# A change to a kernel

A Trainium2 kernel in raw Bass. Each change is traced through the code before it is run; then its result is given, and at the end why.

## The inputs

From the reference program:

~~~python
kernel_name = 'mk_decoder_preln_d1_seqx_r8_9a05ab'
~~~

The reference program's inputs, by name, type and shape:

~~~text
x: float32 [4, 256, 256]
ctx_512: float32 [4, 256, 64]
L0_attn_Wq: float32 [256, 1024]
L0_attn_Wk: float32 [256, 2048]
L0_attn_Wv: float32 [256, 2048]
L0_attn_Wb: float32 [256, 16]
L0_attn_Wa: float32 [256, 8]
L0_attn_A_log: float32 [8]
L0_attn_dt_bias: float32 [8]
L0_attn_conv_q_w: float32 [1024, 1, 4]
L0_attn_conv_k_w: float32 [2048, 1, 4]
L0_attn_conv_v_w: float32 [2048, 1, 4]
L0_attn_Wg: float32 [256, 1024]
L0_attn_norm_w: float32 [128]
L0_attn_Wo: float32 [1024, 256]
L0_xattn_Wq: float32 [64, 64]
L0_xattn_Wk: float32 [64, 64]
L0_xattn_gamma_raw: float32 []
L0_ffn_gate_w: float32 [8, 256]
L0_ffn_base_gate_up: float32 [256, 1408]
L0_ffn_base_down: float32 [704, 256]
L0_ffn_expert_gate_up: float32 [8, 256, 1408]
L0_ffn_expert_down: float32 [8, 704, 256]
~~~

## The kernel

This version passes the check below. Parts that the changes do not touch are left out, as marked.

~~~python
from contextlib import ExitStack
import numpy as np
import concourse.bass as bass
from concourse import mybir
F32 = mybir.dt.float32
ALU = mybir.AluOpType
ACT = mybir.ActivationFunctionType
P = 128
BATCH, SEQ, HID = 4, 256, 256
T = BATCH * SEQ
KT_H = HID // P
TT_N = T // P
HEADS, DH = 8, 128
STEPS = 64
CH = SEQ // STEPS
MU = 2 * STEPS
BC = BATCH * CH
# ... lines 18 to 30 left out
def mask_table():
# ... lines 32 to 52 left out
    return {k: v.astype(np.float32) for k, v in out.items()}
# ... lines 54 to 56 left out
for _name, _m in MASKS.items():
# ... lines 58 to 64 left out
        self.h, self.par, self.use = h, par, use
def run_heads(step):
    head = lambda h: Head(h, h % 2, h // 2) if 0 <= h < HEADS else None
    for s in range(HEADS + 3):
        step(head(s), head(s - 1), head(s - 2), head(s - 3))
def number(A, B, C, E):
    return A.h if A else B.h + 1 if B else C.h + 2 if C else E.h + 3
def four(kind):
    return [(kind, b) for b in range(BATCH)]
FIRST, BLOCKS_64, LAST = "first", "blocks of 64", "last"
FILL = {FIRST: {"B": [("pair", n) for n in range(BC // 2)]},
        1: {"E": [("out", 0)], "B": [("vtok", 0)]},
        2: {"B": [("vtok", 1)]},
        3: {"B": [("vtok", 2)]},
        4: {"E": [("out", 1)], "B": [("gate", 0)]},
        5: {"B": [("vtok", 3)]},
        6: {"B": [("kend", 0)]},
        7: {"E": [("out", 2)]},
        8: {"B": [("kend", 1)]},
        9: {"B": [("kend", 2), ("gate", 1)]},
        10: {"B": [("p32", 0), ("p32", 1)], "E": [("out", 3)]},
        11: {"B": [("t32", 0), ("t32", 1)]},
        BLOCKS_64: {"B": [("x32", 0), ("x32", 1)]},
        LAST: {"B": [("p64", 0), ("p64", 1), ("t64", 0), ("t64", 1)]}}
PLACES = [FIRST] + list(range(12)) + [BLOCKS_64, LAST]
LAG = {"A": 0, "B": 1, "C": 2, "E": 3}
# ... lines 91 to 97 stand in the diff
def order_table():
# ... lines 99 to 105 stand in the diff
    return out
ORDER = order_table()
AT_ORDER = list(ORDER)
PER_HEAD = {kind: sum(1 for k, h, _ in ORDER if k == kind and h == 0) for kind, _, _ in ORDER}
def bank_of(kind, h, n):
    return ORDER[kind, h, n] % B_BANKS
def attention(nc, ctx, t, dram):
    sb, sem = t["sb"], t["sem"]
# ... lines 114 to 134 left out
    wbuf = [sb(f"wbuf{i}", [P, KT_H, 5, DH]) for i in range(2)]
    wo = [sb(f"wo{i}", [P, HID]) for i in range(2)]
    wg = [sb(f"wg{i}", [P, KT_H, DH]) for i in range(2)]
    cwh = [sb(f"cwh{i}", [P, 5, CONV]) for i in range(2)]
    sh = [sb(f"sh{i}", [P, 4, BC]) for i in range(2)]
    kT = [sb(f"kT{i}", [P, BATCH, CH, MU]) for i in range(2)]
    qE = [sb(f"qE{i}", [P, BATCH, CH, STEPS]) for i in range(2)]
    vtok = [sb(f"vtok{i}", [P, BATCH, CH, DH]) for i in range(2)]
    mq = [sb(f"mq{i}", [P, BATCH, CH, STEPS]) for i in range(2)]
    gate = [sb(f"gate{i}", [P, T]) for i in range(2)]
    R = sb("R", [P, BATCH, DH])
    U = R
    S = sb("S", [P, BATCH, DH])
    oT = sb("oT", [P, BATCH, SEQ])
# ... lines 149 to 151 left out
    kend = sb("kend", [P, BATCH, CH - 1, DH])
# ... lines 153 to 168 left out
    aT = sb("aT", [P, BATCH, CH, MU])
    TT = [sb(f"TT{i}", [P, BATCH, CH, MU]) for i in range(2)]
# ... lines 171 to 179 left out
    bankA, bankB, bankN, bankC = t["banks"][0:2], t["banks"][2:5], t["banks"][5], t["banks"][6:8]
    zs = vraw[:, 0:BC // 2 * 24].rearrange("p (n c) -> p n c", c=24)
    zt = vraw[:, 512:512 + 384].rearrange("p (i n) -> p i n", i=3)
    flat = [w[:, :, :, :].rearrange("p b c n -> p (b c n)") for w in (kT[1], vtok[1], TT[1])]
# ... lines 184 to 191 left out
    zero = oT[:, 0, :]
# ... lines 193 to 255 left out
    osums_turned = sem("osums_turned")
    factor_done = sem("factor_done")
    qe_done = sem("qe_done")
    b_mm = sem("b_mm")
    at_done = sem("at_done")
    qk_used = sem("qk_used")
    kend_done = sem("kend_done")
    vtok_done = sem("vtok_done")
# ... lines 264 to 267 left out
    tt_done = sem("tt_done")
# ... lines 269 to 272 left out
    inv_step = sem("inv_step")
    inv_done = sem("inv_done")
    inv_out = sem("inv_out")
    x1_done = sem("x1_done")
    tt_in = sem("tt_in")
    tt_odd = sem("tt_odd")
    ks_mm = sem("ks_mm")
    r_done = sem("r_done")
    u_mm = sem("u_mm")
    u_done = sem("u_done")
    o_mm = sem("o_mm")
    o_done = sem("o_done")
    s_mm = sem("s_mm")
    s_done = sem("s_done")
    osq_done = sem("osq_done")
    oss_mm = sem("oss_mm")
    kt_copied = sem("kt_copied")
    og_step = sem("og_step")
# ... lines 291 to 296 left out
    raised = {"pe": [o_mm, oss_mm, u_mm], "dve": [acc_done, og_step], "act": [osq_done]}
# ... lines 298 to 300 left out
    left = {"pair": qk_used, "kend": kend_done, "vtok": vtok_done, "p32": p32_done, "t32": t32_done, "x32": x32_done,
            "p64": p64_done, "t64": tt_done, "out": acc_done, "gate": gate_done}
# ... lines 303 to 307 left out
    def item_done(eng, kind, h, n):
        eng.wait_ge(b_mm, ORDER[kind, h, n] + 1)
    def head_weights(i, h):
        w, j = (("Wq", 0), ("Wk", 0), ("Wk", 1), ("Wv", 0), ("Wv", 1))[i]
        return dram[w].rearrange("(k p) (j h n) -> p k j h n", p=P, n=DH, h=HEADS)[:, :, j, h, :]
    diag = a_blocks.rearrange("(n q r i) -> q r n i", n=BC, q=BLOCKS, r=NB)
# ... lines 314 to 319 stand in the diff
            sp.dma_start(acc[:, 2 * i:2 * i + 2, :], x_rows[:, 2 * i:2 * i + 2, :]).then_inc(x_in[i], 16)
        sp.dma_start(wab[:, :, 0:16], dram["Wb"].rearrange("(k p) n -> p k n", p=P)).then_inc(small_in, 16)
        sp.dma_start(wab[:, :, 16:24], dram["Wa"].rearrange("(k p) n -> p k n", p=P)).then_inc(small_in, 16)
        sp.dma_start(rows[:, 0, :], dram["A_log"].rearrange("(a n) -> a n", a=1).to_broadcast([P, HEADS])).then_inc(small_in, 16)
        sp.dma_start(rows[:, 1, :], dram["dt_bias"].rearrange("(a n) -> a n", a=1).to_broadcast([P, HEADS])).then_inc(small_in, 16)
        for i, (w, j) in enumerate((("cq", 0), ("ck", 0), ("ck", 1), ("cv", 0), ("cv", 1))):
# ... lines 326 to 332 left out
        sp.dma_start(gam[:, 0:1], dram["gamma"].rearrange("(a n) -> a n", a=1).to_broadcast([P, 1])).then_inc(mix_in, 16)
# ... lines 334 to 370 left out
        def rows_to(A_h, out, done):
            for i in range(2):
                src = halves[i][A_h * BC // 2:(A_h + 1) * BC // 2, :].rearrange("(a n) t -> a (n t)", a=1)
                sp.dma_start(out[:, i * BC // 2:(i + 1) * BC // 2, :].rearrange("p n t -> p (n t)"),
                             src.to_broadcast([P, BC // 2 * STEPS])).then_inc(done, 16)
# ... lines 376 to 379 left out
        def decay_rows(h):
            if h:
                sp.wait_ge(qe_done, 2 * h)
            rows_to(h, ex, ex_in)
        def scatter(B):
# ... lines 385 to 389 left out
            for q in (0, 2, 1, 3):
                rows_ = slice(q * NB, (q + 1) * NB)
                sp.dma_start(TT[B.par][rows_, :, :, rows_].rearrange("p b c n -> p (b c) n"),
                             back[q]).then_inc(tt_odd if q % 2 else tt_in, 16)
        def step(A, B, C, E):
            s = number(A, B, C, E)
# ... lines 396 to 403 left out
            if s == HEADS:
                sp.wait_ge(at_done, 8 * HEADS)
                sp.wait_ge(qk_used, 8 * HEADS)
                sp.wait_ge(qe_done, 2 * HEADS)
# ... lines 408 to 411 left out
            if A:
                if A.h >= 2:
                    sp.wait_ge(b_mm, ORDER["gate", A.h - 2, 1] + 1)
                sp.dma_start(wg[A.par][:, :, :], dram["Wg"].rearrange("(k p) (h n) -> h p k n", p=P, n=DH)[A.h]).then_inc(wg_in[A.par], 16)
# ... lines 416 to 435 left out
        run_heads(step)
    PROJ = [1, 2, 0, 3, 4]
    def context_products(pe, first, end):
        mm = nc.tensor.matmul
        if first == 0:
            pe.wait_ge(ctx_in, 48)
        for i in range(first, end):
            bank = bankC[i % 2]
# ... lines 444 to 448 left out
            elif i == 2:
                for k in range(2):
                    last = nc.tensor.transpose(bank[0:CTX, k * CTX:(k + 1) * CTX], wqk[:, k * CTX:(k + 1) * CTX], ident[0:CTX, 0:CTX])
            elif i < 7:
                pe.wait_ge(ctx_used, 3)
                w, half = (i - 3) // 2, (i - 3) % 2
                last = mm(bank[0:CTX, :], wqkT[:, w * CTX:(w + 1) * CTX], hT[:, half * 512:(half + 1) * 512], start=True, stop=True)
            else:
                pe.wait_ge(ctx_used, 7)
                for k in range(2):
                    n = 2 * (i - 7) + k
                    last = mm(bank[:, k * SEQ:(k + 1) * SEQ], qcT[:, n * P:(n + 1) * P],
                              kcT[:, n // 2 * SEQ:(n // 2 + 1) * SEQ], start=True, stop=True)
            last.then_inc(ctx_mm, 1)
    def context_copies(act, first, end):
        dst = [hT[:, 0:512], hT[:, 512:T], wqkT, qcT[:, 0:512], qcT[:, 512:T], kcT[:, 0:512], kcT[:, 512:T]] \
            + [simout[:, i * 512:(i + 1) * 512] for i in range(4)]
        for i, d in list(enumerate(dst))[first:end]:
            act.wait_ge(ctx_mm, i + 1)
            rows_, cols = d.shape[0], d.shape[1]
            nc.scalar.activation(d, bankC[i % 2][0:rows_, 0:cols], ACT.Copy).then_inc(ctx_used, 1)
    def tensor_program(pe):
        mm = nc.tensor.matmul
        raise_once(pe, "pe")
        pe.wait_ge(masks_in, 16)
        for n in range(4):
            pe.wait_ge(xn_done, 2 * n + 2)
            for k in range(4):
                tile, kt = 2 * n + k // 2, k % 2
                last = nc.tensor.transpose((bankB + [bankN])[n][:, k * P:(k + 1) * P], xn[:, tile, kt * P:(kt + 1) * P], ident)
            last.then_inc(xnt_mm, 1)
        def gate_logits():
            pe.wait_ge(small_in, 16 * 10)
            pe.wait_ge(xnt_done, 4)
            for n in range(BC // 2):
                for kt in range(KT_H):
                    for i, bc in enumerate((n, n + BC // 2)):
                        last = mm(bankN[i * STEPS:(i + 1) * STEPS, n * 24:(n + 1) * 24], xnT[:, kt, bc * STEPS:(bc + 1) * STEPS], wab[:, kt, :],
                                  start=kt == 0, stop=kt == 1)
            last.then_inc(z_mm, 1)
        def scalar_products():
            pe.wait_ge(g_done, 1)
            gf = g_sb[:, :, :].rearrange("p h n -> p (h n)")
            for i in range(2):
                half_ = slice(i * STEPS, (i + 1) * STEPS)
                mm(bankC[i][0:HEADS * BC // 2, 256:256 + STEPS], gf[half_, :],
                          mask("upto", i * STEPS, STEPS), start=True, stop=True)
            pe.wait_ge(beta_done, 1)
            for k in range(4):
                for i in range(2):
                    half_ = slice(i * STEPS, (i + 1) * STEPS)
                    out = bankC[i][:, k * 64:(k + 1) * 64]
                    if k < 3:
                        last = mm(out, mask(("cum", "rest", "ones")[k], i * STEPS, STEPS), gf[half_, :], start=True, stop=True)
                    else:
                        for j, m in enumerate(("even", "odd")):
                            last = mm(out, mask(m, i * STEPS, STEPS), beta_sb[half_, j, :, :].rearrange("p h n -> p (h n)"),
                                      start=j == 0, stop=j == 1)
            last.then_inc(scal_mm, 1)
        def proj(A, p):
# ... lines 509 to 515 left out
            for kt in range(KT_H):
                last = mm(bankA[p % 2][:, :], wbuf[A.par][:, kt, wblk, :], xnT[:, kt, (p % 2) * 512:(p % 2 + 1) * 512],
                          start=kt == 0, stop=kt == 1)
            last.then_inc(proj_done, 1)
        def gates(B, i, bank):
            if i == 0:
                pe.wait_ge(wg_in[B.par], 16 * (B.use + 1))
            for kt in range(KT_H):
                last = mm(bank[:, :], wg[B.par][:, kt, :], xnT[:, kt, i * 512:(i + 1) * 512], start=kt == 0, stop=kt == 1)
            return last
        def norm(A, i):
            pe.wait_ge(sq_done, 6 * A.h + i + 1)
            if i == 0 and A.h >= 3:
                pe.wait_ge(osums_turned, A.h - 2)
            elif i == 0 and A.h:
                pe.wait_ge(sums_done, 6 * A.h)
            elif i == 0:
# ... lines 533 to 536 left out
            for q in range(4):
                last = mm(bankN[32 * q:32 * q + 32, at:at + P], ones[:, 0:32],
                          sq[i % 2].rearrange("p (c t) -> p c t", t=P)[:, :, 32 * q:32 * q + 32], start=True, stop=True)
            last.then_inc(norm_mm, 1)
        def item(kind, n, X):
# ... lines 542 to 549 left out
            if kind in ("pair", "vtok", "kend"):
                b = n
                if b == 0 and kind != "kend":
                    pe.wait_ge(silu_done, 10 * h + {"pair": 6, "vtok": 10}[kind])
                if kind == "kend":
                    pe.wait_ge(kt_copied, 4 * h + 4)
                for c in range(2 if kind == "pair" else CH):
                    out = bank[:, c * P:(c + 1) * P]
                    if kind == "pair":
                        last = mm(bank[:, c * (MU + STEPS):(c + 1) * (MU + STEPS)], kraw[:, 2 * n + c, :], kq[:, 2 * n + c, :], start=True, stop=True)
                    elif kind == "kend":
                        last = nc.tensor.transpose(out, kT[par][:, c, n, :], ident)
                    else:
                        at = (b * CH + c) * MU
# ... lines 564 to 569 left out
            elif kind == "t32":
# ... lines 571 to 573 left out
            elif kind == "x32":
                pe.wait_ge(t32_done, 2 * h + n + 1)
            elif kind == "p64":
# ... lines 577 to 579 left out
            for k in range(BC // 2):
                m = n * (BC // 2) + k
                a_m, t_m = aT[:, m // CH, m % CH, :], TT[par][:, m // CH, m % CH, :]
                cols = slice(k * STEPS, (k + 1) * STEPS)
                if kind == "p32":
                    for g in range(2):
                        src, out = slice(2 * g * NB, (2 * g + 1) * NB), slice((2 * g + 1) * NB, (2 * g + 2) * NB)
                        last = mm(bank[out, k * NB:(k + 1) * NB], a_m[src, out], X1[src, m, :], start=True, stop=True)
                elif kind == "t32":
                    for g in range(2):
                        src, out = slice((2 * g + 1) * NB, (2 * g + 2) * NB), slice(2 * g * NB, (2 * g + 1) * NB)
                        last = mm(bank[out, k * NB:(k + 1) * NB], P32[src, m, :], t_m[src, src], start=True, stop=True)
                elif kind == "x32":
                    last = nc.tensor.transpose(bank[0:64, cols], t_m[0:64, 0:64], ident[0:64, 0:64])
                elif kind == "p64":
                    last = mm(bank[64:128, cols], a_m[0:64, 64:128], XP[0:64, m, :], start=True, stop=True)
                else:
                    last = mm(bank[0:64, cols], XP[64:128, m, :], t_m[64:128, 64:128], start=True, stop=True)
            last.then_inc(b_mm, 1)
        def scan(C, slot):
            c, ph = slot // 3, slot % 3
            h, par = C.h, C.par
            if ph == 0 and c > 0:
                for b in range(BATCH):
                    if some(12 * h + 4 * c):
                        pe.wait_ge(s_done, 12 * h + 4 * c)
                    last = mm(bankC[0][:, b * P:(b + 1) * P], kT[par][:, b, c, :], S[:, b, :], start=True, stop=True)
                last.then_inc(ks_mm, 1)
            if ph == 1:
                if some(4 * h + c):
                    pe.wait_ge(o_done, 4 * h + c)
                if c == 0:
                    if h == 0:
                        pe.wait_ge(ctx_used, 11)
                    pe.wait_ge(vtok_done, 4 * h + 4)
                    pe.wait_ge(tt_done, 2 * h + 2)
                for b in range(BATCH):
                    if c > 0:
                        pe.wait_ge(r_done, 12 * h + 4 * (c - 1) + b + 1)
                    last = mm(bankC[1][:, b * P:(b + 1) * P], TT[par][:, b, c, :], R[:, b, :] if c else vtok[par][:, b, c, :],
                              start=True, stop=True)
                last.then_inc(u_mm, 1)
            if ph == 2:
                pe.wait_ge(u_done, 4 * h + c + 1)
                if c == 0:
                    pe.wait_ge(qe_done, 2 * h + 2)
                    pe.wait_ge(qk_used, 8 * h + 8)
                    pe.wait_ge(kend_done, 3 * h + 3)
                    if h:
                        pe.wait_ge(r_done, 12 * h)
                for b in range(BATCH):
                    out = bankC[1][:, b * STEPS:(b + 1) * STEPS]
                    if c > 0:
                        mm(out, S[:, b, :], qE[par][:, b, c, :], start=True, stop=False)
                    last = mm(out, U[:, b, :], mq[par][:, b, c, :], start=c == 0, stop=True)
                last.then_inc(o_mm, 1)
                if c < CH - 1:
# ... lines 637 to 642 stand in the diff
            if E.h:
                pe.wait_ge(osums_turned, E.h)
            for q in range(4):
                last = mm(bankN[32 * q:32 * q + 32, 0:2 * P], ones[:, 0:32],
                          osq[:, :].rearrange("p (n t) -> p n t", t=P)[:, :, 32 * q:32 * q + 32], start=True, stop=True)
            last.then_inc(oss_mm, 1)
# ... lines 649 to 657 left out
        def out_proj(E, n, bank):
            if n == 0:
                pe.wait_ge(wo_in[E.par], 16 * (E.use + 1))
                pe.wait_ge(og_step, E.h + 2)
            for k in range(2):
                tile = 2 * n + k
                last = mm(bank[:, k * HID:(k + 1) * HID], og[:, tile * P:(tile + 1) * P], wo[E.par][:, :], start=True, stop=True)
            return last
# ... lines 666 to 672 stand in the diff
            fill(FIRST)
            if E:
# ... lines 675 to 681 stand in the diff
                fill(slot)
                if s == 1 and slot < 11:
                    context_products(pe, slot, slot + 1)
                if s == HEADS + 1 and 2 <= slot < 2 + TT_N:
                    mix_turn(slot - 2)
                if A and 6 <= slot < 10:
# ... lines 688 to 698 left out
        run_heads(step)
    def scalar_program(act):
# ... lines 701 to 711 left out
        for n in range(4):
            act.wait_ge(xnt_mm, n + 1)
            a(xnT[:, :, 2 * n * P:(2 * n + 2) * P].rearrange("p k (m c) -> p m k c", m=2),
              (bankB + [bankN])[n][:, :].rearrange("p (m k c) -> p m k c", m=2, k=2), ACT.Copy).then_inc(xnt_done, 1)
        n1, n2 = BC // 2 * HEADS, BC // 2 * HEADS * 2
        def gate_values():
            act.wait_ge(z_mm, 1)
            act.wait_ge(small_in, 160)
            a(zs[:, :, :], bankN[:, 0:BC // 2 * 24].rearrange("p (n c) -> p n c", c=24), ACT.Copy).then_inc(sp_step, 1)
# ... lines 721 to 726 left out
        def scalar_values():
            act.wait_ge(scal_mm, 1)
            for i in range(2):
                a(g_rows[0:HEADS * BC // 2, i * STEPS:(i + 1) * STEPS], bankC[i][0:HEADS * BC // 2, 256:256 + STEPS],
                  ACT.Copy).then_inc(rows_done, 1)
            for i in range(2):
                v = bankC[i][:, 0:256].rearrange("p (i h n) -> p i h n", i=4, h=HEADS)
                ns = slice(i * BC // 2, (i + 1) * BC // 2)
# ... lines 735 to 746 left out
        def silu(A, p):
# ... lines 748 to 753 left out
            if p == 4 and some(A.h):
                act.wait_ge(qe_done, 2 * A.h)
            if p == 6 and A.h:
                item_done(act, "vtok", A.h - 1, 3)
            dst = {0: kraw, 1: kraw, 2: qraw, 3: vraw, 4: vraw}[p // 2]
            src, chunks, j = y[half][:, :, :].rearrange("p b t -> p (b t)"), slice(half * 8, half * 8 + 8), (0, 1, 0, 0, 1)[p // 2]
            if p // 2 == 2:
                out = qraw[:, chunks, :]
            elif p // 2 < 2:
# ... lines 763 to 779 left out
        def pair_decays(A):
            act.wait_ge(dr_step, 2 * A.h + 2)
            if A.h:
                act.wait_ge(qk_used, 8 * A.h)
# ... lines 784 to 792 left out
        def out_square(C, head):
            act.wait_ge(o_done, 4 * C.h + 4)
            act.wait_ge(oss_mm, C.h + 1)
            act.wait_ge(norm_mm, 6 * head + 6)
            a(osq[:, :], oT[:, :, :].rearrange("p b t -> p (b t)"), ACT.Square).then_inc(osq_done, 1)
        def sigmoids():
            act.wait_ge(simb_in, 16)
            act.wait_ge(at_done, 8 * HEADS)
            act.wait_ge(qk_used, 8 * HEADS)
# ... lines 802 to 808 left out
        def keep_k(B):
            for b in range(BATCH):
                if b == 0:
                    act.wait_ge(silu_done, 10 * B.h + 4)
                if b == 0 and (not isinstance(B.h, int) or B.h >= 2):
                    act.wait_ge(ks_mm, 3 * (B.h - 1))
                    item_done(act, "kend", B.h - 2, 2)
                a(kT[B.par][:, b, :, :], kraw[:, b * CH:(b + 1) * CH, :], ACT.Copy).then_inc(kt_copied, 1)
        def item(kind, n, B):
            if kind not in ("vtok", "p32", "t32", "x32", "p64", "t64", "kend", "gate"):
# ... lines 819 to 821 left out
            if kind == "kend":
                if n == 0:
                    act.wait_ge(sh_done, B.h + 1)
                if B.h:
                    act.wait_ge(s_mm, 3 * (B.h - 1) + n + 1)
                for b in range(BATCH):
                    at = b * CH + n
                    last = a(kend[:, b, n, :], bank[:, b * P:(b + 1) * P], ACT.Copy, scale=sh[B.par][:, 1, at:at + 1])
                last.then_inc(kend_done, 1)
# ... lines 831 to 834 left out
            if kind == "vtok":
# ... lines 836 to 840 left out
                for c in range(CH):
                    last = a(vtok[B.par][:, b, c, :], bank[:, c * P:(c + 1) * P], ACT.Copy, scale=kn[:, b * CH + c:b * CH + c + 1])
                last.then_inc(vtok_done, 1)
                return
            ms = slice(n * (BC // 2), (n + 1) * (BC // 2))
            full = bank[:, :].rearrange("p (m c) -> p m c", c=STEPS)
            tiles32 = bank[:, 0:BC // 2 * NB].rearrange("p (m c) -> p m c", c=NB)
            tt = TT[B.par][:, :, :, :].rearrange("p b c n -> p (b c) n")
# ... lines 849 to 851 left out
            elif kind == "t32":
                a(tt[0:32, ms, 32:64], tiles32[0:32, :, :], ACT.Copy)
                a(tt[64:96, ms, 96:128], tiles32[64:96, :, :], ACT.Copy).then_inc(t32_done, 1)
            elif kind == "x32":
                a(XP[0:64, ms, :], full[0:64, :, :], ACT.Copy).then_inc(x32_done, 1)
            elif kind == "p64":
                a(XP[64:128, ms, :], full[64:128, :, :], ACT.Copy).then_inc(p64_done, 1)
            else:
                a(tt[0:64, ms, 64:128], full[0:64, :, :], ACT.Copy).then_inc(tt_done, 1)
        def scan(C, slot):
            c, ph = slot // 3, slot % 3
            if ph == 2:
                act.wait_ge(o_mm, 4 * C.h + c + 2)
                if c == 0:
                    if C.h == 0:
# ... lines 867 to 878 stand in the diff
            s = number(A, B, C, E)
            fill(FIRST)
            if A and s not in EXP_AT:
                nc.scalar.preload_act_table_set(LN_EXP)
                decays(A)
            if B:
                keep_k(B)
                gather(B)
            for slot in range(12):
                if A and s not in EXP_AT and slot == 0:
                    pair_decays(A)
                if C:
                    scan(C, slot)
# ... lines 892 to 913 left out
        run_heads(step)
    def vector_program(dve):
# ... lines 916 to 925 left out
        for n in range(TT_N):
            v.tensor_scalar(xn[:, n, :], acc[:, n, :], mv[:, n, 0:1], rstd[:, n:n + 1], ALU.subtract, ALU.mult).then_inc(xn_done, 1)
        n1, n2 = BC // 2 * HEADS, BC // 2 * HEADS * 2
        za = zt[:, 0, 0:n1].rearrange("p (n h) -> p n h", h=HEADS)
        def gate_sums():
            dve.wait_ge(sp_step, 1)
            v.tensor_tensor(za, zs[:, :, 16:24], rows[:, 1:2, :].to_broadcast([P, BC // 2, HEADS]), ALU.add).then_inc(sp_step, 1)
            dve.wait_ge(sp_step, 2)
            v.scalar_tensor_tensor(out=zt[:, 1, 0:n1], in0=zt[:, 0, 0:n1], scalar=-1.0, in1=zt[:, 0, 0:n1], op0=ALU.mult,
                                   op1=ALU.min).then_inc(sp_step, 1)
        def gate_ends():
            dve.wait_ge(sp_step, 7)
            v.scalar_tensor_tensor(out=zt[:, 0, 0:n1], in0=zt[:, 0, 0:n1], scalar=0.0, in1=zt[:, 1, 0:n1], op0=ALU.max,
                                   op1=ALU.add).then_inc(sp_step, 1)
            dve.wait_ge(sp_step, 8)
            v.scalar_tensor_tensor(out=g_sb[:, :, :].rearrange("p h n -> p n h"), in0=za, scalar=-1.0,
                                   in1=eA[:, :].rearrange("p (a h) -> p a h", a=1).to_broadcast([P, BC // 2, HEADS]), op0=ALU.mult,
                                   op1=ALU.mult).then_inc(g_done, 1)
            v.tensor_scalar(zt[:, 2, 0:n2], zt[:, 2, 0:n2], 1.0, 0.5, ALU.add, ALU.mult).then_inc(sp_step, 1)
# ... lines 945 to 950 left out
        def conv(A, p, taps):
            cb = PROJ[p // 2]
            src = bankA[p % 2][:, :].rearrange("p (b t) -> p b t", b=2)
            for k in taps:
# ... lines 955 to 958 left out
                v.scalar_tensor_tensor(out=y[p % 2][:, :, k:], in0=src[:, :, 0:SEQ - k], scalar=cwh[A.par][:, cb, 3 - k:4 - k],
                                       in1=y[p % 2][:, :, k:], op0=ALU.mult, op1=ALU.add).then_inc(conv_step, 1)
        def topk(n, first, end):
            w = simw[n % 2][:, :]
            for k in range(first, end):
# ... lines 964 to 970 left out
                elif k % 2 == 0:
# ... lines 972 to 975 left out
        def norm_sum(A, i):
# ... lines 977 to 982 left out
            v.transpose(turned[:, 0:32 * n], bankN[:, 0:32 * n]).then_inc(turn_done, 1)
# ... lines 984 to 989 left out
            else:
                v.tensor_scalar(qn[:, A.h, :], got, 1e-24, DH * EPS, ALU.max, ALU.mult).then_inc(sums_done, 2)
        def fold_beta(A):
# ... lines 993 to 999 left out
            v.scalar_tensor_tensor(out=minus_beta[:, :], in0=beta_n[:, :], scalar=-1.0, in1=scal[:, :, 3, :][:, A.h, :], op0=ALU.mult,
                                   op1=ALU.mult).then_inc(beta_step, 1)
            dve.wait_ge(beta_step, 3 * A.h + 2)
            v.tensor_tensor(beta_n[:, :], beta_n[:, :], scal[:, :, 3, :][:, A.h, :], ALU.mult).then_inc(beta_step, 1)
        def item(kind, n, B):
# ... lines 1005 to 1011 left out
            b, cs = n // 2, slice(n % 2 * 2, n % 2 * 2 + 2)
# ... lines 1013 to 1015 left out
            v.tensor_tensor(aT[:, b, cs, :].rearrange("p c (t j) -> p c t j", j=2), both[:, :, 0:MU].rearrange("p c (t j) -> p c t j", j=2),
                            dx[:, 2 * n:2 * n + 2, :].rearrange("p c (n a) -> p c n a", a=1).to_broadcast([P, 2, STEPS, 2]),
                            ALU.mult).then_inc(at_done, 1)
            if n == 0 and B.h >= 2:
                dve.wait_ge(o_mm, 4 * (B.h - 1) + 1)
            v.tensor_tensor(mq[B.par][:, b, cs, :], both[:, :, MU:MU + STEPS], dm[:, 2 * n:2 * n + 2, :], ALU.mult).then_inc(qk_used, 1)
        def turn_blocks(B):
# ... lines 1023 to 1025 left out
            tt = TT[B.par][:, :, :, :].rearrange("p b c n -> p (b c) n")
            for n in range(2):
                ms = slice(n * BC // 2, (n + 1) * BC // 2)
                for g in range(2):
                    rows_ = slice(2 * g * NB, (2 * g + 1) * NB)
                    v.transpose(X1[rows_, ms, :], tt[rows_, ms, rows_]).then_inc(x1_done, 1)
        def scan(C, slot):
            c, ph = slot // 3, slot % 3
            h, par = C.h, C.par
            if ph == 0 and c > 0:
                if some(3 * h + c):
                    dve.wait_ge(ks_mm, 3 * h + c)
                for b in range(BATCH):
                    v.scalar_tensor_tensor(out=R[:, b, :], in0=bankC[0][:, b * P:(b + 1) * P],
                                           scalar=sh[par][:, 0, b * CH + c:b * CH + c + 1], in1=vtok[par][:, b, c, :],
                                           op0=ALU.mult, op1=ALU.add).then_inc(r_done, 1)
            if ph == 1:
                dve.wait_ge(u_mm, 4 * h + c + 2)
                if c == 0:
                    if some(4 * h):
                        dve.wait_ge(o_mm, 4 * h + 1)
                v.tensor_tensor(U[:, :, :], bankC[1][:, :].rearrange("p (b n) -> p b n", b=BATCH),
                                sh[par][:, 3, :].rearrange("p (b c a) -> p b c a", b=BATCH, a=1)[:, :, c, :].to_broadcast([P, BATCH, DH]),
# ... lines 1049 to 1059 stand in the diff
            v.tensor_scalar(gam[:, 2:3], gam[:, 1:2], 0.5, None, ALU.mult).then_inc(gam_done, 1)
            v.tensor_scalar(gam[:, 3:4], gam[:, 1:2], -1.0, 1.0, ALU.mult, ALU.add).then_inc(gam_done, 1)
        def mix_mask(n):
            if n == 0:
                dve.wait_ge(sig_done, 2)
            dve.wait_ge(topk_step, 2 * ROUNDS * (n + 1))
            v.scalar_tensor_tensor(out=t["am"][:, n, :], in0=t["simb"][:, n, :], scalar=thr[:, n:n + 1], in1=t["am"][:, n, :],
                                   op0=ALU.is_ge, op1=ALU.mult).then_inc(am_done, 1)
        def mix_add(n):
            dve.wait_ge(am_turned, n + 1)
            dve.wait_ge(am_done, n + 1)
            v.tensor_tensor(t["simb"][:, n, :], t["am"][:, n, :], bankA[n % 2][:, 0:SEQ], ALU.add).then_inc(mix_done, 1)
        def out_gate(C):
            dve.wait_ge(osq_done, C.h + 2)
            v.scalar_tensor_tensor(out=og[:, :], in0=oT[:, :, :].rearrange("p b t -> p (b t)"), scalar=normw[:, 0:1],
                                   in1=gate[C.par][:, :], op0=ALU.mult, op1=ALU.mult).then_inc(og_step, 1)
        def out_rms(E):
            dve.wait_ge(oss_mm, E.h + 2)
            dve.wait_ge(sums_done, 6 * min(E.h + 3, HEADS))
            v.transpose(turned[:, 0:2 * P], bankN[:, 0:2 * P]).then_inc(osums_turned, 1)
            dve.wait_ge(osums_turned, E.h + 1)
            v.scalar_tensor_tensor(out=factor[:, :], in0=turned[:, 0:2 * P].rearrange("p (n r) -> p n r", r=32)[:, :, 0], scalar=1.0 / DH, in1=qn[:, E.h, :],
                                   op0=ALU.mult, op1=ALU.add).then_inc(osums_done, 1)
        def out_add(E, n, bank):
            if n == 0:
                dve.wait_ge(factor_done, E.h + 1)
            for k in range(2):
                tile = 2 * n + k
                last = v.scalar_tensor_tensor(out=acc[:, tile, :], in0=bank[:, k * HID:(k + 1) * HID],
                                              scalar=factor[:, tile:tile + 1], in1=acc[:, tile, :], op0=ALU.mult, op1=ALU.add)
            last.then_inc(acc_done, 1)
# ... lines 1091 to 1097 stand in the diff
            fill(FIRST)
            if E:
                out_rms(E)
            s, tiles = number(A, B, C, E), tiles_of(number(A, B, C, E))
            for slot in range(12):
                if s == 0 and slot == 0:
                    gate_sums()
                if s == 0 and slot == 1:
                    gate_ends()
                if A and 1 <= slot <= 10:
                    conv(A, slot - 1, (1,))
                if C:
                    scan(C, slot)
                if A and 1 <= slot <= 10:
                    conv(A, slot - 1, (2, 3))
                fill(slot)
                if tiles and slot == 0:
                    topk(tiles[0], 0, 5 if A else 8)
                if A and tiles and slot == 2:
                    topk(tiles[0], 5, 9)
                if not A and tiles and 1 <= slot <= 3:
                    topk(tiles[0], 4 * slot + 4, 4 * slot + 8)
                if not A and tiles and slot == 4:
# ... lines 1121 to 1128 stand in the diff
                    turn_blocks(B)
                if A and slot == 10:
                    norm_sum(A, 0)
                    fold_beta(A)
                if A and slot == 11:
                    if tiles:
                        topk(tiles[0], 9, 2 * ROUNDS)
# ... lines 1136 to 1141 stand in the diff
        run_heads(step)
    def gpsimd_program(pool):
        g = nc.gpsimd
        g.memset(zero, 0.0).then_inc(zero_done, 1)
        pool.wait_ge(masks_in, 16)
        pool.wait_ge(small_in, 160)
# ... lines 1148 to 1152 left out
        def norm(A):
            pool.wait_ge(sums_done, 6 * A.h + 4)
            if some(4 * A.h):
                pool.wait_ge(vtok_done, 4 * A.h)
            g.tensor_tensor(kn[:, :], ksum[:, :], half.to_broadcast([P, BC]), ALU.pow).then_inc(kn_done, 1)
        def out_rms(E):
            pool.wait_ge(osums_done, E.h + 1)
            g.tensor_tensor(factor[:, :], factor[:, :], minus_half.to_broadcast([P, TT_N]), ALU.pow).then_inc(factor_done, 1)
        def differences(h):
# ... lines 1162 to 1164 left out
            g.tensor_tensor(dr[:, :, :], dr[:, :, :], g_cols[:, h, :].rearrange("p (n a) -> p n a", a=1).to_broadcast([P, BC, STEPS]),
# ... lines 1166 to 1169 left out
        def fold_beta(A):
# ... lines 1171 to 1175 left out
            g.tensor_tensor(dx[:, :, :], dm[:, :, :], minus_beta[:, :].rearrange("p (n a) -> p n a", a=1).to_broadcast([P, BC, STEPS]),
                            ALU.mult).then_inc(fold_done, 1)
        def scalars(A):
            h = A.h
            if not isinstance(h, int) or h >= 2:
                pool.wait_ge(r_done, 12 * (h - 1))
                pool.wait_ge(u_done, 4 * (h - 1))
                pool.wait_ge(s_done, 12 * (h - 1))
            g.tensor_copy(sh[A.par][:, 0:3, :].rearrange("p a k -> p (a k)"),
                          scal[:, :, 0:3, :].rearrange("p h a k -> p h (a k)")[:, h, :])
            g.tensor_copy(sh[A.par][:, 3, :], beta_n[:, :]).then_inc(sh_done, 1)
        def q_decay(A):
            for i in range(2):
                pool.wait_ge(silu_done, 10 * A.h + 5 + i)
                if i == 0:
                    pool.wait_ge(ex_done, A.h + 1)
                    if not isinstance(A.h, int) or A.h >= 2:
                        if some(4 * (A.h - 1)):
                            pool.wait_ge(o_mm, 4 * (A.h - 1) + 1)
                g.tensor_tensor(qE[A.par][:, 2 * i:2 * i + 2, :, :].rearrange("p b c t -> p (b c) t"), qraw[:, i * 8:(i + 1) * 8, :],
                                ex[:, i * 8:(i + 1) * 8, :], ALU.mult).then_inc(qe_done, 1)
        def clear(B):
            if B.h == 1:
                pool.wait_ge(sim_out, 64)
            elif B.h >= 2:
                pool.wait_ge(u_mm, 4 * (B.h - 1) + 1)
            stale = TT[B.par][:, :, :, 3 * NB:].rearrange("p b c n -> p (b c) n")
            g.memset(stale if B.h >= 2 else TT[B.par][:, :, :, :].rearrange("p b c n -> p (b c n)"), 0.0).then_inc(tt_zero, 1)
# ... lines 1204 to 1214 left out
        def invert(B):
            n = 3 + 2 * (NB - 1) - 1
            pool.wait_ge(blk_in, 64 * (B.h + 1))
            for j in range(NB - 1):
# ... lines 1219 to 1221 left out
                g.tensor_tensor(step_term, inv[:, 0:r, j:j + 1].to_broadcast([P, r, k]), blk[:, j:j + 1, j + 1:].to_broadcast([P, r, k]),
                                ALU.mult).then_inc(inv_step, 1)
                pool.wait_ge(inv_step, n * B.h + 2 * j + 4)
                g.tensor_tensor(inv[:, 0:r, j + 1:], inv[:, 0:r, j + 1:], step_term, ALU.add).then_inc(inv_done if j == NB - 2 else inv_step, 1)
        def step(A, B, C, E):
# ... lines 1227 to 1239 left out
            if A:
                if A.h == 0:
                    pool.wait_ge(scal_done, 4)
                    g.tensor_scalar(scal[:, :, 0, :], scal[:, :, 0, :], -1.0, None, ALU.mult).then_inc(scal_done, 1)
# ... lines 1244 to 1252 left out
        run_heads(step)
# ... lines 1254 to 1261 left out
def feed_forward(nc, t, dram):
    sb, sem, acc, thr = t["sb"], t["sem"], t["acc"], t["thr"]
# ... lines 1264 to 1289 left out
    slot = sb("f_slot", [P, 2, TT_N], mybir.dt.uint32)
# ... lines 1291 to 1376 left out
        for par in range(2):
# ... lines 1378 to 1392 left out
    def tensor_program(pe):
        mm = nc.tensor.matmul
# ... lines 1395 to 1402 left out
        def logits():
            pe.wait_ge(f_x2t, TT_N)
            for n in range(TT_N):
                for k in range(KT_H):
                    last = mm(dn[1][:, n * EXPERTS:(n + 1) * EXPERTS], x2T[:, k, n * P:(n + 1) * P], gwT[:, k, :], start=k == 0, stop=k == 1)
            last.then_inc(f_lg_mm, 1)
        def ranks():
            pe.wait_ge(f_picked, 1)
            m = picked[:, 0, :, :].rearrange("p n e -> p (n e)")
            mm(dn[1][:, 64:128], later, m, start=True, stop=True)
            mm(dn[1][:, 128:192], ones_m, m, start=True, stop=True).then_inc(f_rank_mm, 1)
        def gate_up(job, xt, e, part):
            for c in (2 * part, 2 * part + 1):
# ... lines 1416 to 1418 left out
                for k in range(KT_H):
                    last = mm(gu[c][:, 0:FFH], xt[:, k, :], wgu[:, e, k, at:at + FFH], start=k == 0, stop=k == 1)
# ... lines 1421 to 1430 left out
        def turn_job(job, par, e, products, turn=None):
# ... lines 1432 to 1452 left out
            elif not isinstance(job, int) or job >= 2:
                pe.wait_ge(f_add, job - 1)
            pe.wait_ge(f_at, 2 * job + 2)
            for k in range(FT):
                rows = FT_ROWS[k]
                last = mm(dn[par][:, 0:HID], aT[0:rows, par, k, :], wdn[0:rows, e, k, :], start=k == 0, stop=k == FT - 1)
# ... lines 1459 to 1486 left out
    def scalar_program(act):
# ... lines 1488 to 1490 left out
        def inv_std(i, g):
            k = 2 * i + g
            cols = slice(g * TT_N // 2, (g + 1) * TT_N // 2)
# ... lines 1494 to 1519 left out
        def copy_t(job, par, turn=None):
# ... lines 1521 to 1531 left out
        def turn_job(job, par, turn=None):
# ... lines 1533 to 1545 left out
    def vector_program(dve):
# ... lines 1547 to 1563 left out
        def shifts(g):
            cols = slice(g * TT_N // 2, (g + 1) * TT_N // 2)
            dve.wait_ge(f_rstd, 2 * g + 2)
            link(v.tensor_scalar(shift[:, 0, cols], rstd[:, 0, cols], gam[:, 3:4], None, ALU.mult))
            v.tensor_scalar(shift[:, 1, cols], shift[:, 0, cols], 1.0, None, ALU.add).then_inc(f_term, 1)
            v.tensor_tensor(shift[:, 2, cols], shift[:, 0, cols], mv[:, 0, cols, 0], ALU.mult).then_inc(f_term, 1)
            dve.wait_ge(f_term, 2 * g + 2)
        def mixed(g):
            for n in range(g * TT_N // 2, (g + 1) * TT_N // 2):
                dve.wait_ge(t["mix_done"], n + 1)
                v.scalar_tensor_tensor(out=acc[:, n, :], in0=acc[:, n, :], scalar=shift[:, 1, n:n + 1], in1=simb[:, n, :], op0=ALU.mult,
                                       op1=ALU.add).then_inc(f_x2, 1)
        def center(g):
            cols = slice(g * TT_N // 2, (g + 1) * TT_N // 2)
            dve.wait_ge(f_mv, TT_N + (g + 1) * TT_N // 2)
            dve.wait_ge(f_rstd, 4 + 2 * g + 2)
            v.scalar_tensor_tensor(out=shift[:, 3, cols], in0=mv[:, 1, cols, 0], scalar=-1.0, in1=rstd[:, 1, cols], op0=ALU.mult,
                                   op1=ALU.mult).then_inc(f_shift, 1)
# ... lines 1582 to 1597 left out
        def choose():
# ... lines 1599 to 1608 left out
            io = iota.rearrange("p (a e) -> p a e", a=1).to_broadcast([P, TT_N, EXPERTS])
            for j in range(2):
                last = v.tensor_tensor(hot[:, j, :, :], io, idxf[:, :, j:j + 1].to_broadcast([P, TT_N, EXPERTS]), ALU.is_equal)
            link(last)
            v.tensor_tensor(picked[:, 0, :, :], hot[:, 0, :, :], hot[:, 1, :, :], ALU.add).then_inc(f_picked, 1)
        def weigh():
            dve.wait_ge(f_exp, 1)
            link(v.tensor_scalar(small[:, 2, :], small[:, 1, :], 1.0, None, ALU.add))
            link(v.reciprocal(small[:, 2, :], small[:, 2, :]))
            link(v.tensor_tensor(small[:, 3, :], small[:, 1, :], small[:, 2, :], ALU.mult))
        def place():
# ... lines 1620 to 1646 left out
        def gated(job, par):
            for half in range(2):
# ... lines 1649 to 1652 left out
                v.tensor_tensor(av[:, par, half * FFH:(half + 1) * FFH], sg[:, half, :], gu[2 * half + 1][:, 0:FFH],
                                ALU.mult).then_inc(f_act, 1)
        def add_base(job, n):
            dve.wait_ge(f_dn_mm, job + 1)
            dve.wait_ge(f_fix, n + 1)
            v.tensor_tensor(acc[:, n, :], dn[job % 2][:, 0:HID], acc[:, n, :], ALU.add).then_inc(f_add, 1)
# ... lines 1659 to 1664 left out
        def add_back(k):
# ... lines 1666 to 1669 left out
            v.scalar_tensor_tensor(out=acc[:, n, :], in0=back[k % 4][:, :], scalar=small[:, 2 + j, n:n + 1], in1=acc[:, n, :],
                                   op0=ALU.mult, op1=ALU.add).then_inc(f_back, 1)
# ... lines 1672 to 1719 left out
def build(nc, dram):
    with ExitStack() as ctx:
        t = {}
        t["sem"] = lambda name: ctx.enter_context(nc.semaphore(name))
        t["banks"] = [ctx.enter_context(nc.psum_tensor(f"bank{i}", [P, 512], F32)) for i in range(8)]
# ... lines 1725 to 1785 left out
~~~

## The check

Each version is built for the chip and then run in the instruction-level simulator with its race detector on. The run must end, and the outputs must be finite and agree with the reference within bounds. A version can fail by a data race, a semaphore race, a deadlock, NaN or inf, wrong values, a read of memory that it has not written, or a refusal by the build. The simulator fills memory that was never written with NaN and refuses most reads of bytes that still belong to an earlier tile.

## Change 1, to the kernel above

~~~diff
--- before.py
+++ after.py
@@ -91,7 +91,10 @@
 B_BANKS = 3
 SCALARS_AT = 3
 EXP_AT = {0: 10, 1: 8}
-def items_at(place):
+LAST_SCAN = {1: 0, 2: 1, 4: 2, 5: 3}
+def items_at(place, step):
+    if step == HEADS + 1:
+        return [("E", [("out", LAST_SCAN[place])])] if place in LAST_SCAN else []
     return FILL.get(place, {}).items()
 def tiles_of(step):
     return [] if step < 2 else [step - 2] if step < HEADS else [HEADS - 2, HEADS - 1] if step == HEADS else []
@@ -99,7 +102,7 @@
     out = {}
     for step in range(HEADS + 3):
         for place in PLACES:
-            for stage, items in items_at(place):
+            for stage, items in items_at(place, step):
                 if 0 <= step - LAG[stage] < HEADS:
                     for kind, n in items:
                         out[kind, step - LAG[stage], n] = len(out)
@@ -314,6 +317,8 @@
     def block_out(eng, u, q):
         rows_ = slice(q * NB, (q + 1) * NB)
         return eng.dma_start(diag[q][:, 8 * u:8 * u + 8, :], aT[rows_, 2 * u:2 * u + 2, :, rows_].rearrange("p b c n -> p (b c) n"))
+    def states(C, c):
+        return kT[0][:, :, 0, :] if C.h == HEADS - 1 and c == 1 else S
     def sync_program(sp):
         x_rows = dram["x"].rearrange("b s d -> (b s) d").rearrange("(n p) d -> p n d", p=P)
         for i in range(4):
@@ -637,6 +642,34 @@
                     for b in range(BATCH):
                         last = mm(bankC[0][:, b * P:(b + 1) * P], kend[:, b, c, :], U[:, b, :], start=True, stop=True)
                     last.then_inc(s_mm, 1)
+        def last_scan(C, slot):
+            c, ph = slot // 3, slot % 3
+            h, par = C.h, C.par
+            if ph == 0 and c > 0:
+                pe.wait_ge(s_done, 12 * h + 4 * c)
+                for b in range(BATCH):
+                    last = mm(bankC[0][:, b * P:(b + 1) * P], kT[par][:, b, c, :], states(C, c - 1)[:, b, :], start=True, stop=True)
+                last.then_inc(ks_mm, 1)
+            if ph == 1:
+                scan(C, slot)
+            if ph == 2:
+                pe.wait_ge(u_done, 4 * h + c + 1)
+                if c == 0:
+                    pe.wait_ge(qe_done, 2 * h + 2)
+                    pe.wait_ge(qk_used, 8 * h + 8)
+                    pe.wait_ge(kend_done, 3 * h + 3)
+                    pe.wait_ge(r_done, 12 * h)
+                    pe.wait_ge(osums_turned, h)
+                if c < CH - 1:
+                    for b in range(BATCH):
+                        last = mm(bankC[0][:, b * P:(b + 1) * P], kend[:, b, c, :], U[:, b, :], start=True, stop=True)
+                    last.then_inc(s_mm, 1)
+                for b in range(BATCH):
+                    out = bankN[:, 2 * P + b * STEPS:2 * P + (b + 1) * STEPS]
+                    if c > 0:
+                        mm(out, states(C, c - 1)[:, b, :], qE[par][:, b, c, :], start=True, stop=False)
+                    last = mm(out, U[:, b, :], mq[par][:, b, c, :], start=c == 0, stop=True)
+                last.then_inc(o_mm, 1)
         def out_sums(E):
             pe.wait_ge(osq_done, E.h + 2)
             pe.wait_ge(sums_done, 6 * min(E.h + 3, HEADS))
@@ -666,7 +699,7 @@
         def step(A, B, C, E):
             stages = {"A": A, "B": B, "C": C, "E": E}
             def fill(place):
-                for stage, items in items_at(place):
+                for stage, items in items_at(place, number(A, B, C, E)):
                     if stages[stage]:
                         for kind, n in items:
                             item(kind, n, stages[stage])
@@ -675,7 +708,9 @@
                 out_sums(E)
             s = number(A, B, C, E)
             for slot in range(12):
-                if C:
+                if C and C.h == HEADS - 1:
+                    last_scan(C, slot)
+                elif C:
                     scan(C, slot)
                 if s == 0 and slot == SCALARS_AT:
                     scalar_products()
@@ -867,12 +902,13 @@
                         act.wait_ge(slots_zeroed, 16 * SLOT_TILES)
                     act.wait_ge(og_step, C.h + 1)
                     act.wait_ge(osq_done, C.h + 1)
-                a(oT[:, :, c * STEPS:(c + 1) * STEPS], bankC[1][:, 0:BATCH * STEPS].rearrange("p (b t) -> p b t", b=BATCH),
+                o = bankN[:, 2 * P:4 * P] if C.h == HEADS - 1 else bankC[1][:, 0:BATCH * STEPS]
+                a(oT[:, :, c * STEPS:(c + 1) * STEPS], o.rearrange("p (b t) -> p b t", b=BATCH),
                   ACT.Copy).then_inc(o_done, 1)
         def step(A, B, C, E):
             stages = {"A": A, "B": B, "C": C, "E": E}
             def fill(place):
-                for stage, items in items_at(place):
+                for stage, items in items_at(place, number(A, B, C, E)):
                     if stages[stage]:
                         for kind, n in items:
                             item(kind, n, stages[stage])
@@ -1049,11 +1085,12 @@
                                 ALU.mult).then_inc(u_done, 1)
             if ph == 2 and c < CH - 1:
                 dve.wait_ge(s_mm, 3 * h + c + 1)
+                new, old = states(C, c), states(C, c - 1)
                 for b in range(BATCH):
                     if c == 0:
-                        v.tensor_copy(S[:, b, :], bankC[0][:, b * P:(b + 1) * P]).then_inc(s_done, 1)
+                        v.tensor_copy(new[:, b, :], bankC[0][:, b * P:(b + 1) * P]).then_inc(s_done, 1)
                     else:
-                        v.scalar_tensor_tensor(out=S[:, b, :], in0=S[:, b, :], scalar=sh[par][:, 2, b * CH + c:b * CH + c + 1],
+                        v.scalar_tensor_tensor(out=new[:, b, :], in0=old[:, b, :], scalar=sh[par][:, 2, b * CH + c:b * CH + c + 1],
                                                in1=bankC[0][:, b * P:(b + 1) * P], op0=ALU.mult, op1=ALU.add).then_inc(s_done, 1)
         def gamma_parts():
             dve.wait_ge(gam_done, 1)
@@ -1091,7 +1128,7 @@
         def step(A, B, C, E):
             stages = {"A": A, "B": B, "C": C, "E": E}
             def fill(place):
-                for stage, items in items_at(place):
+                for stage, items in items_at(place, number(A, B, C, E)):
                     if stages[stage]:
                         for kind, n in items:
                             item(kind, n, stages[stage])
@@ -1121,8 +1158,6 @@
                     gamma_parts()
                 if not A and tiles and 4 <= slot <= 8:
                     topk(tiles[1], 2 * slot - 8, 2 * slot - 6)
-                if s == HEADS + 1 and slot < TT_N:
-                    mix_mask(slot)
                 if s == HEADS + 1 and 3 <= slot < 3 + TT_N:
                     mix_add(slot - 3)
                 if B and slot == 9:
@@ -1136,6 +1171,8 @@
                     norm_sum(A, 1)
             if not A and tiles:
                 topk(tiles[1], 10, 2 * ROUNDS)
+                for n in range(TT_N):
+                    mix_mask(n)
             fill(LAST)
             if C:
                 out_gate(C)
~~~

### Trace

1. The hunks, in order.
   - `items_at(place, step)`: at step HEADS+1 = 9 only the "out" items remain, at places 1, 2, 4, 5 (n = 0..3). `ORDER` is rebuilt from it.
   - `states(C, c)`: for head 7, c == 1 gives `kT[0][:, :, 0, :]`, otherwise `S`.
   - PE `last_scan`: head 7 only. State update goes before output; output goes to `bankN` columns 256..511; the wait on `o_done` before state products is gone, and `osums_turned >= 7` is added.
   - The PE step calls `last_scan` for C.h == 7.
   - ACT scan reads `bankN[:, 256:512]` for head 7.
   - DVE scan writes `new` and reads `old`.
   - DVE `mix_mask` moves from slots 0..7 of step 9 to the end of step 8, after `topk(tiles[1], 10, ...)`.

2. Which step holds head 7's scan? `run_heads` passes C = head(s-2), so head 7 is C at s = 9, with A = B = None and E = head 6. Step 9 in the old table holds E items "out" 0..3 at places 1, 4, 7, 10; B items drop out since step - 1 = 8. So the new table keeps the same four items in the same order, with the same numbers. `ORDER["out", 6, n]` uses step 9 - LAG 3 = 6, so it matches. Step 10 has E = head 7 and uses `FILL` unchanged. All three visible engine fills pass `number(A, B, C, E)` = C.h + 2 = 9. At step 9, B is None, so no B item is lost.

3. Does any other caller of `items_at` keep the old signature? Printed callers are `order_table`, PE, ACT and DVE; each is altered. gpsimd's step has hidden lines, but no Pool fill is printed.

4. `states`: at c = 0, `new = S`, `old = states(C, -1) = S` (unused). At c = 1, `new = kT[0][:, :, 0, :]`, `old = S`. At c = 2, `new = S`, `old = kT[0] chunk 0`. Shapes: kT is [P, BATCH, CH, MU] with MU = 128, so the slice is [P, 4, 128], equal to S. For h < 7 all give S. Head 7 has par 1, so its keys are in kT[1].

5. Who last uses kT[0]? Head 6 (par 0): PE `ks` products at step 8 and the "kend" transposes. The new write at h = 7, c = 1 by DVE follows `s_mm >= 3*7 + 2 = 23`. s_mm is raised by PE matmuls after all head 6 products, and MATMULs complete in program order, as the Trainium skill's TensorE page states. ACT's `keep_k` for head 6 wrote it earlier, and PE waited on `kt_copied` before using it. Does `flat` alias kT[1], vtok[1] and TT[1], rather than kT[0]? Yes, it lists index 1 only. Another kT[0] user might be the `t["simb"]` or mix buffers, whose definitions are not printed; `sigmoids` waits `at_done` and `qk_used` at 64, and the sync step at s == HEADS waits `at_done`, `qk_used`, `qe_done`, none of which covers kT. `qk_used` and `at_done` guard aT, dm, dx and similar scratch. A kT[0] alias would need `ks_mm` or a later PE count such as `s_mm`, so the printed waits do not suggest one.

6. S hazards in head 7. At c = 0, DVE writes S after `s_mm >= 22`. Earlier readers of S are head 6's c = 3 output products, before that matmul on PE. At c = 1, PE reads `states(C, 0) = S` in ks (wait `s_done >= 84 + 4 = 88`) and in the output. DVE writes kT[0] instead, so the output of c = 1, issued after the s products, may still read S safely. At c = 2, DVE writes S after `s_mm >= 24`, raised after c = 1's output reads of S on PE in order. PE's c = 2 output reads `states(C, 1)` = kT[0], not S. The c = 3 ks waits `s_done >= 96`, and output reads `states(C, 2)` = S. c = 2's DVE reads `old` = kT[0], its own earlier write; `ks_mm >= 23` and `u_mm` in between follow PE's wait on `s_done >= 92`, so completion has been observed transitively. c = 1 reading S is closed likewise by 88.

7. bankC[0]: ks for c = 1 overwrites it after `s_done >= 88`, so DVE's reads are done. The s products at c follow `u_done`, which follows R in DVE order; PE's ph 1 also waits `r_done` for all four batches. That closes the bank between DVE and PE.

8. U and R are one buffer. At c, R is rewritten by DVE in ph 0 of c + 1 while PE's output products of c may still read U. In the old order the output products came before the s products, so `s_mm` covered them. Now the output matmuls follow `s_mm`. DVE at slot 3(c+1) waits `ks_mm >= 21 + c + 1`; ks is issued by PE after the output products of c, and matmuls complete in order, so U is read before R is written. For c = 3 nothing rewrites R afterwards.

9. DVE's U write at ph 1 waits `u_mm >= 4h + c + 2`, against the u products; the offset of one is an initial raise (`raised` lists u_mm). bankC[1] no longer carries output for head 7. PE ph 1 goes through `scan`, which waits `o_done >= 28 + c`; for c = 0 that is all of head 6's outputs read. Is bankC[1] at c + 1 free of DVE's U read of c? PE waited `u_done >= 28 + c + 1` in ph 2.

10. bankN in head 7. Output writes columns 256..511 with start at c = 0 and accumulation c > 0 per batch: `start=True` on batch b clears the bank's bits, then the U product accumulates on its own columns immediately. Pairs are adjacent, so no open group is lost. Other users: `out_sums(E = 6)` writes columns 0..255 at the head of step 9, then DVE `out_rms` transposes `bankN[:, 0:256]` and raises `osums_turned` to 7. PE waits `osums_turned >= 7` before output c = 0: closed. ACT read of c versus PE write of c + 1: PE ph 1 of c + 1 waits `o_done >= 28 + c + 1`. So ACT has finished. After c = 3, step 10's `out_sums(E = 7)` waits `osq_done >= 9`, raised by ACT after `o_done >= 32`. The head 7 norm, with columns `at`, ended at step 7. `fill` items use B_BANKS = 3 banks, bankB, and `mix_turn` reads show bankA in `mix_add`. No collision remains.

11. ACT waits `o_mm >= 28 + c + 2`, raised by the last output product. PE's s products now precede, but counting is the same. mq and qE waits use `o_mm` of earlier heads only.

12. `mix_mask` move. At step 8 the DVE block `if not A and tiles:` runs after the loop; `tiles` is non-empty and A None at s = 8 only, as `tiles_of(9)` is []. `mix_mask(0)` waits `sig_done >= 2`, and each n waits `topk_step >= 2*ROUNDS*(n+1)`, raised by DVE itself. Is `sig_done` raised by ACT in time? `sigmoids` waits `simb_in`, `at_done >= 64` and `qk_used >= 64`. Head 7's pair items are B's at step 8 FIRST, so DVE raises both before the block. The place of `sigmoids` in ACT's step is in left-out lines. If ACT calls it in step 9 after `scan`, or in step 8 after `out_square(C)`, does a cycle form? DVE stalls before `fill(LAST)` and `out_gate(C = 6)`. ACT's step 8 LAST items p64, t64 need PE; PE's p64 and t64 need ACT copies and X1 from slot 9. ACT's `scan` of head 7 at c = 0 waits `og_step >= 8`, i.e. DVE's `out_gate(6)`, now after the masks, and `o_mm >= 30`, which needs U from DVE step 9. Hence a deadlock arises only if `sigmoids` stands after those ACT waits.

13. Evidence on the position: old `mix_mask(0)` ran at step 9 slot 0, after DVE's scan slot 0, which for c = 0 does nothing. DVE's U for slot 1 followed it, and ACT's head 7 scan at slot 2 needs that U. So the passing order already needed `sigmoids` ahead of ACT's step 9 slot 2, that is in step 8, or early in step 9. ACT waits left between are step 8's `fill(LAST)` and `out_square(C = 6)`, which need `o_done` and `oss_mm >= 7` (E = 5, step 8), not DVE's `out_gate(6)`. ACT's step 9 `out` items are not handled by ACT. DVE's `out_rms(6)` at step 9 follows the masks, but ACT's copies before slot 2 do not use it. LAST's DVE items, if any, are not visible; ACT's kinds include p64 and t64. So `sigmoids` stays reachable.

14. `am` and `simb` memory: masks now write `am` during late step 8. Does this overlap memory still used by step 8? The `sigmoids` output `am` already exists by `sig_done`, so its bytes are already free. The in-place write is ordered with `mix_turn` through `am_done`, and `thr` is written by DVE's `topk`, covered by `topk_step`.

15. DVE operands: `new` in SBUF, one PSUM input, partitions 0. `out_add` for E = 6 at places 1, 2, 4, 5: place 1 waits `factor_done`, raised by Pool after `osums_done`, at the head of step 9. PE's out item at place 1 needs `og_step >= 8`, available from step 8's end. PE at slot 2 waits `osums_turned >= 7`, which DVE issues before its slot 0. bankB reuse follows the unchanged numbering, with head 7's older t64 items read by ACT in step 8.

16. The forecast is a pass. The riskiest new access is the output after the state product: U is still read when DVE may rewrite R, and `ks_mm` closes it through in-order matmuls, while `states` keeps the old state intact. The residual risk is the left-out position of `sigmoids` and any hidden alias of kT[0].

Verdict before the run: it passes the check (chance of passing: 75 in 100).

### Result

The version passed the check. It also gave the right result on a Trainium2 chip.

## Why change 1 passed

A near version failed with a data race:

~~~text
PsumBankConflict: PSUM bank conflict (core 0): DVE READ(bank7) and the earlier PE WRITE(bank7) both use PSUM bank 7, partitions 0-31, and nothing orders them: the earlier instruction is PE instruction #2270 and engine DVE is only synchronized with PE instructions through #2268.
Prior Instruction I-3707 :  PE Matmult out=[dt.float32@bank7_set+384:[[512, 128], [1, 128]]] in=[dt.float32@vtok1_set+1536:[[2048, 128], [1, 128]], dt.float32@TT1_set+1536:[[2048, 128], [1, 128]]] start_tensor_calc=True stop_tensor_calc=True tile_size=(128, 128) tile_position=(0, 0)  update:S[last_u]++1
[cut]
~~~

From that version to this one (the hunks that bear on the fault; 2 others are left out):

~~~diff
--- before.py
+++ after.py
@@ -283,5 +283,4 @@
     r_done = sem("r_done")
     u_mm = sem("u_mm")
-    last_ks, last_u, last_U, last_s = sem("last_ks"), sem("last_u"), sem("last_U"), sem("last_s")
     u_done = sem("u_done")
     o_mm = sem("o_mm")
@@ -645,24 +646,13 @@
             c, ph = slot // 3, slot % 3
             h, par = C.h, C.par
-            out = [bankN[:, 2 * P + b * STEPS:2 * P + (b + 1) * STEPS] for b in range(BATCH)]
             if ph == 0 and c > 0:
+                pe.wait_ge(s_done, 12 * h + 4 * c)
                 for b in range(BATCH):
-                    pe.wait_ge(s_done, 12 * h + 4 * (c - 1) + b + 1)
-                    mm(bankC[0][:, b * P:(b + 1) * P], kT[par][:, b, c, :], S[:, b, :], start=True, stop=True).then_inc(last_ks, 1)
+                    last = mm(bankC[0][:, b * P:(b + 1) * P], kT[par][:, b, c, :], states(C, c - 1)[:, b, :], start=True, stop=True)
+                last.then_inc(ks_mm, 1)
             if ph == 1:
-                if c == 0:
-                    pe.wait_ge(o_done, 4 * h)
-                    pe.wait_ge(vtok_done, 4 * h + 4)
-                    pe.wait_ge(tt_done, 2 * h + 2)
-                for b in range(BATCH):
-                    if c > 0:
-                        pe.wait_ge(r_done, 12 * h + 4 * (c - 1) + b + 1)
-                    mm(bankC[1][:, b * P:(b + 1) * P], TT[par][:, b, c, :], R[:, b, :] if c else vtok[par][:, b, c, :],
-                       start=True, stop=True).then_inc(last_u, 1)
-                if c > 0:
-                    pe.wait_ge(o_done, 4 * h + c)
-                    for b in range(BATCH):
-                        mm(out[b], S[:, b, :], qE[par][:, b, c, :], start=True, stop=False)
+                scan(C, slot)
             if ph == 2:
+                pe.wait_ge(u_done, 4 * h + c + 1)
                 if c == 0:
                     pe.wait_ge(qe_done, 2 * h + 2)
@@ -1093,35 +1086,10 @@
             if ph == 2 and c < CH - 1:
                 dve.wait_ge(s_mm, 3 * h + c + 1)
+                new, old = states(C, c), states(C, c - 1)
                 for b in range(BATCH):
                     if c == 0:
-                        v.tensor_copy(S[:, b, :], bankC[0][:, b * P:(b + 1) * P]).then_inc(s_done, 1)
+                        v.tensor_copy(new[:, b, :], bankC[0][:, b * P:(b + 1) * P]).then_inc(s_done, 1)
                     else:
-                        v.scalar_tensor_tensor(out=S[:, b, :], in0=S[:, b, :], scalar=sh[par][:, 2, b * CH + c:b * CH + c + 1],
-                                               in1=bankC[0][:, b * P:(b + 1) * P], op0=ALU.mult, op1=ALU.add).then_inc(s_done, 1)
-        def last_scan(C, slot):
-            c, ph = slot // 3, slot % 3
-            h, par = C.h, C.par
-            if ph == 0 and c > 0:
-                for b in range(BATCH):
-                    dve.wait_ge(last_ks, 4 * (c - 1) + b + 1)
-                    v.scalar_tensor_tensor(out=R[:, b, :], in0=bankC[0][:, b * P:(b + 1) * P],
-                                           scalar=sh[par][:, 0, b * CH + c:b * CH + c + 1], in1=vtok[par][:, b, c, :],
-                                           op0=ALU.mult, op1=ALU.add).then_inc(r_done, 1)
-            if ph == 1:
-                if c == 0:
-                    dve.wait_ge(o_mm, 4 * h + 1)
-                for n in range(2):
-                    dve.wait_ge(last_u, 4 * c + 2 * n + 2)
-                    bs = slice(2 * n, 2 * n + 2)
-                    v.tensor_tensor(U[:, bs, :], bankC[1][:, 2 * n * P:(2 * n + 2) * P].rearrange("p (b n) -> p b n", b=2),
-                                    sh[par][:, 3, :].rearrange("p (b c a) -> p b c a", b=BATCH, a=1)[:, bs, c, :].to_broadcast([P, 2, DH]),
-                                    ALU.mult).then_inc(last_U, 1)
-            if ph == 2 and c < CH - 1:
-                for b in range(BATCH):
-                    dve.wait_ge(last_s, 4 * c + b + 1)
-                    if c == 0:
-                        v.tensor_copy(S[:, b, :], bankC[0][:, b * P:(b + 1) * P]).then_inc(s_done, 1)
-                    else:
-                        v.scalar_tensor_tensor(out=S[:, b, :], in0=S[:, b, :], scalar=sh[par][:, 2, b * CH + c:b * CH + c + 1],
+                        v.scalar_tensor_tensor(out=new[:, b, :], in0=old[:, b, :], scalar=sh[par][:, 2, b * CH + c:b * CH + c + 1],
                                                in1=bankC[0][:, b * P:(b + 1) * P], op0=ALU.mult, op1=ALU.add).then_inc(s_done, 1)
         def gamma_parts():
@@ -1176,7 +1144,5 @@
                 if A and 1 <= slot <= 10:
                     conv(A, slot - 1, (1,))
-                if C and C.h == HEADS - 1:
-                    last_scan(C, slot)
-                elif C:
+                if C:
                     scan(C, slot)
                 if A and 1 <= slot <= 10:
~~~

Two orders matter most here. PE issues head 7's state products before its output products, so DVE could replace a state that an output still reads. `states` closes this: c = 1 writes `kT[0][:, :, 0, :]`, so c = 1's output still reads `S`. At c = 2 DVE writes `S` after `s_mm` reaches 24, raised behind c = 1's output on PE.

The other is PSUM bank 7, `bankC[1]`. Here `last_scan` calls `scan(C, slot)`, which raises `u_mm` once, after all four batches, and DVE's `tensor_tensor` waits `dve.wait_ge(u_mm, 4 * h + c + 2)` before reading.

The near version raised `last_u` per product, and DVE read the first half after `4 * c + 2 * n + 2`, that is after two. Its message names PE #2270, writing bank7 column 384 from `vtok1`: batch 3 of c = 0. DVE was synchronized only through #2268, likely batch 1. The columns are disjoint, but the Trainium skill's PSUM page says that guarding goes by bank and quadrant, not by address. The message states the same rule. What the near version would do on a chip was not run; the page measures such pairs as an error.

The trace in hindsight. The forecast was right. Steps 6, 8 and 9 decided it; step 9's `u_mm` line is the one that the near version lost. Step 1 is false in "the wait on `o_done` before state products is gone": the old `scan` has no such wait there; its `o_done` wait is in ph 1, and `last_scan` keeps it through `scan(C, slot)`. The recounted semaphore values (22 to 24, 88 to 96, 30) hold.

Steps 5, 12, 13 and 14 left the place of `sigmoids`, and what shares memory with `kT[0]` or `am`, to left-out lines. The pass settles both for the simulator: no deadlock, no race. Step 3 on Pool, and step 10 on `mix_turn`, also rested on left-out lines.

To carry over. When a reader is released after part of a PSUM bank is written, check the later writes to the same bank and quadrant, not the columns. When products are reordered past a state update, check that the old state keeps its own buffer until its last reader is done.
